# A change to a kernel

A Trainium2 kernel in raw Bass. Each change is traced through the code before it is run; then its result is given, and at the end why.

## The inputs

From the reference program:

~~~python
kernel_name = 'mk_flamingo_gated_d1_seqx_r4_ab7b42'
~~~

The reference program's inputs, by name, type and shape:

~~~text
x: float32 [4, 512, 1024]
ctx_4096: float32 [4, 64, 1024]
mask_BxSxS2_ff0: float32 [4, 512, 64]
g_xattn: float32 [1]
g_ffn: float32 [1]
L0_xattn_wq: float32 [1024, 4096]
L0_xattn_wk: float32 [1024, 1024]
L0_xattn_wv: float32 [1024, 1024]
L0_xattn_wo: float32 [4096, 1024]
L0_ffn_weight: float32 [1024, 1024]
L0_ffn_bias: float32 [1024]
L0_ffn_gate_w: float32 [8, 1024]
L0_ffn_in_channel_scale: float32 [8, 1024]
L0_ffn_out_channel_scale: float32 [8, 1024]
~~~

## The kernel

This version passes the check below. Parts that the changes do not touch are left out, as marked.

~~~python
from contextlib import ExitStack
import concourse.bass as bass
import numpy as np
from concourse import mybir
ALU = mybir.AluOpType
ACT = mybir.ActivationFunctionType
AX = mybir.AxisListType
F32 = mybir.dt.float32
F32R = mybir.dt.float32r
P = 128
B, S, D = 4, 512, 1024
SK = 64
HQ, HKV, DK = 32, 8, 128
E = 8
EPS = 1e-5
T = B * S
KT = D // P
HP = HQ // 2
HALF = DK // 2
TT = S // P
CTX = B * SK
GP = HKV // 2
NLN = T // P
PB = 2
NQ = 4
QW = D // NQ
BT = 256
NB = T // BT
WO_BUFS = 4
EARLY_SLOTS = 5
KEPT_SLOTS = 13
BLK = 32
NBLK = S // BLK
SOFTMAX_STEPS = 7
R = 4 * E
STRIP = 32
STRIPS = P // STRIP
def wait(eng, semaphore, count):
    if isinstance(count, int) and count <= 0:
        return
    eng.wait_ge(semaphore, count)
def three(pe, out, hi, lo, rhs_hi, rhs_lo, first, last, **kw):
    pe.matmul(out, hi, rhs_hi, start=first, stop=False, **kw)
    pe.matmul(out, hi, rhs_lo, start=False, stop=False, **kw)
    return pe.matmul(out, lo, rhs_hi, start=False, stop=last, **kw)
def prepare(nc, a, scratch, x_hi, x_lo, w_raw, w_hi, w_lo, ident):
    NU = 2 * HKV
    UNITS = NU + 2
    KH = KT // 2
    XB = 3
    with ExitStack() as ctx:
        def sb(name, shape, dt=F32):
            return ctx.enter_context(nc.sbuf_tensor(name, shape, dt))
        def sem(name):
            return ctx.enter_context(nc.semaphore(name))
        ctx_raw = sb("ctx_raw", [P, KT, CTX])
        ctx_hi = sb("ctx_hi", [P, KT, CTX], F32R)
        ctx_lo = sb("ctx_lo", [P, KT, CTX], F32R)
        spare_raw = ctx_raw[:].rearrange("p k t -> p (k t)").rearrange("p (i k n) -> p i k n", i=2, n=P)
        x_in = sb("x_in", [P, XB, D])
        xn = sb("xn", [P, 2, D])
        k_rot = sb("k_rot", [P, 4, CTX])
        v_hi = sb("v_hi", [P, 2, CTX], F32R)
        v_lo = sb("v_lo", [P, 2, CTX], F32R)
        cos_k = sb("cos_k", [P, CTX])
        sin_k = sb("sin_k", [P, CTX])
        stats = sb("stats", [P, 2, 2, 6])
        mean_var = sb("mean_var", [P, 2, 2])
        var_eps = sb("var_eps", [P, 2])
        rstd = sb("rstd", [P, 2])
        mean_rstd = sb("mean_rstd", [P, 2])
        shift = sb("shift", [P, 2])
        minus_half = sb("minus_half", [P, 1])
        minus_one = sb("minus_one", [P, 1])
        kv_ps = [ctx.enter_context(nc.psum_tensor(f"kv_ps{i}", [P, 512], F32)) for i in range(4)]
        xt_ps = [ctx.enter_context(nc.psum_tensor(f"xt_ps{i}", [P, 4, P], F32)) for i in range(4)]
        ident_in = sem("ident_in")
        tables_in = sem("tables_in")
        ctx_in = [sem(f"ctx_in{h}") for h in range(2)]
        ctx_hi_ready = sem("ctx_hi_ready")
        ctx_lo_ready = sem("ctx_lo_ready")
        w_in = [sem(f"kw_in{i}") for i in range(4)]
        w_hi_ready = sem("kw_hi_ready")
        w_lo_ready = sem("kw_lo_ready")
        kv_done = sem("kv_done")
        k_read = sem("k_read")
        k_roped = sem("k_roped")
        k_stored = sem("k_stored")
        v_hi_ready = sem("v_hi_ready")
        v_lo_ready = sem("v_lo_ready")
        v_stored = [sem(f"v_stored{i}") for i in range(2)]
        x_in_sem = [sem(f"x_in_sem{i}") for i in range(XB)]
        constants_ready = sem("constants_ready")
        stats_ready = sem("stats_ready")
        mean_ready = sem("mean_ready")
        var_ready = sem("var_ready")
        rstd_ready = sem("rstd_ready")
        mean_rstd_ready = sem("mean_rstd_ready")
        shift_ready = sem("shift_ready")
        xn_ready = sem("xn_ready")
        xt_ready = sem("xt_ready")
        x_hi_ready = sem("x_hi_ready")
        x_lo_ready = sem("x_lo_ready")
        block = ctx.enter_context(nc.Block())
        def raw(n):
            return w_raw[:, n % 2] if n % 4 < 2 else spare_raw[:, n % 2]
        def half(h):
            return slice(h * KH, (h + 1) * KH)
        @block.sync
        def _(sp):
            def load_unit(n):
                if n >= 4:
                    sp.wait_ge(w_lo_ready, 2 * (n - 3))
                elif n >= 2:
                    sp.wait_ge(ctx_lo_ready, 2)
                sp.dma_start(raw(n), a["wkv"][n] if n < NU else a["wq"][0, n - NU]).then_inc(w_in[n % 4], 16)
            def load_x(i):
                wait(sp, xn_ready, i - XB + 1)
                sp.dma_start(x_in[:, i % XB], a["x"][i * P:(i + 1) * P, :]).then_inc(x_in_sem[i % XB], 16)
            for h in range(2):
                src = a["ctx_t"].rearrange("(k p) t -> p k t", p=P)[:, half(h)]
                sp.dma_start(ctx_raw[:, half(h)], src).then_inc(ctx_in[h], 16)
                if h == 0:
                    load_unit(0)
                    load_x(0)
            load_unit(1)
            load_x(1)
            load_x(2)
            for n in range(2, UNITS):
                load_unit(n)
                if n + 1 < NLN:
                    load_x(n + 1)
        @block.tensor
        def _(pe):
            for n in range(NU + 1):
                if n < NU:
                    if n >= 4 + HKV:
                        pe.wait_ge(v_lo_ready, n - 4 - HKV + 1)
                    elif n >= 4:
                        pe.wait_ge(k_read, (n - 4) // 2 + 1)
                    for h in range(2):
                        if n == 0:
                            pe.wait_ge(ctx_hi_ready, h + 1)
                            pe.wait_ge(ctx_lo_ready, h + 1)
                        pe.wait_ge(w_hi_ready, 2 * n + h + 1)
                        pe.wait_ge(w_lo_ready, 2 * n + h + 1)
                        for k in range(h * KH, (h + 1) * KH):
                            last = three(pe, kv_ps[n % 4][:, 0:CTX], w_hi[:, n % 2, k, :], w_lo[:, n % 2, k, :],
                                         ctx_hi[:, k, :], ctx_lo[:, k, :], k == 0, k == KT - 1)
                        last.then_inc(kv_done, 1)
                if n >= 1:
                    i = n - 1
                    if i == 0:
                        pe.wait_ge(ident_in, 16)
                    pe.wait_ge(xn_ready, i + 1)
                    wait(pe, x_lo_ready, i - 1)
                    for k in range(KT):
                        last = pe.transpose(xt_ps[2 * (i % 2) + k // 4][:, k % 4, :],
                                            xn[:, i % 2, k * P:(k + 1) * P], ident[:])
                    last.then_inc(xt_ready, 1)
        @block.scalar
        def _(act):
            def split_unit(n):
                act.wait_ge(w_in[n % 4], 16 * (n // 4 + 1))
                for h in range(2):
                    wait(act, kv_done, 2 * (n - 2) + h + 1)
                    nc.scalar.copy(w_hi[:, n % 2, half(h)], raw(n)[:, half(h)]).then_inc(w_hi_ready, 1)
            def normalise(i):
                act.wait_ge(shift_ready, i + 1)
                wait(act, xt_ready, i - 1)
                nc.scalar.activation(xn[:, i % 2], x_in[:, i % XB], ACT.Identity, bias=shift[:, i % 2:i % 2 + 1],
                                     scale=rstd[:, i % 2:i % 2 + 1]).then_inc(xn_ready, 1)
            def value_high(g):
                act.wait_ge(kv_done, 2 * (g + HKV) + 2)
                wait(act, v_stored[g % 2], 32 * (g // 2))
                nc.scalar.copy(v_hi[:, g % 2], kv_ps[g % 4][:, 0:CTX]).then_inc(v_hi_ready, 1)
            def turned(i):
                act.wait_ge(xt_ready, i + 1)
                for j in range(2):
                    last = nc.scalar.copy(x_hi[:, 4 * j:4 * j + 4, i * P:(i + 1) * P], xt_ps[2 * (i % 2) + j][:])
                last.then_inc(x_hi_ready, 1)
            def store_keys(gp):
                act.wait_ge(k_roped, gp + 1)
                for c in range(2):
                    act.dma_start(scratch["keys"][c, gp * P:(gp + 1) * P, :], k_rot[:, 2 * c, :]).then_inc(k_stored, 16)
            def store_values(g):
                act.wait_ge(v_lo_ready, g + 1)
                for c, part in enumerate((v_hi, v_lo)):
                    act.dma_start(scratch["values"][c, g], part[:, g % 2].bitcast(F32)).then_inc(v_stored[g % 2], 16)
            act.dma_start(ident[:], a["ident"]).then_inc(ident_in, 16)
            act.dma_start(cos_k[:], a["cos_k"]).then_inc(tables_in, 16)
            act.dma_start(sin_k[:], a["sin_k"]).then_inc(tables_in, 16)
            for h in range(2):
                act.wait_ge(ctx_in[h], 16)
                nc.scalar.copy(ctx_hi[:, half(h)], ctx_raw[:, half(h)]).then_inc(ctx_hi_ready, 1)
            for n in range(NU + 2):
                split_unit(n)
                if n < NLN:
                    normalise(n)
                if HKV <= n - 1 < NU:
                    value_high(n - 1 - HKV)
                if n >= 2:
                    turned(n - 2)
                if 0 <= n - 2 < HKV and (n - 2) % 2 == 1:
                    store_keys((n - 2) // 2)
                if n - 2 >= HKV:
                    store_values(n - 2 - HKV)
            act.wait_ge(k_stored, 32 * GP)
            for i in range(2):
                act.wait_ge(v_stored[i], 32 * HKV // 2)
        @block.gpsimd
        def _(pool):
            def reciprocal_deviation(i):
                at = (slice(None), slice(i % 2, i % 2 + 1))
                pool.wait_ge(var_ready, i + 1)
                wait(pool, xn_ready, i - 1)
                nc.gpsimd.tensor_tensor(rstd[at], var_eps[at], minus_half[:], ALU.pow).then_inc(rstd_ready, 1)
                pool.wait_ge(rstd_ready, i + 1)
                nc.gpsimd.tensor_tensor(mean_rstd[at], mean_var[:, i % 2, 0:1], rstd[at], ALU.mult).then_inc(mean_rstd_ready, 1)
                pool.wait_ge(mean_rstd_ready, i + 1)
                nc.gpsimd.tensor_tensor(shift[at], mean_rstd[at], minus_one[:], ALU.mult).then_inc(shift_ready, 1)
            nc.gpsimd.memset(minus_half[:], -0.5)
            nc.gpsimd.memset(minus_one[:], -1.0).then_inc(constants_ready, 1)
            pool.wait_ge(constants_ready, 1)
            reciprocal_deviation(0)
            for n in range(UNITS):
                for h in range(2):
                    pool.wait_ge(w_hi_ready, 2 * n + h + 1)
                    nc.gpsimd.tensor_tensor(w_lo[:, n % 2, half(h)], raw(n)[:, half(h)], w_hi[:, n % 2, half(h)].bitcast(F32),
                                            ALU.subtract).then_inc(w_lo_ready, 1)
                if n + 1 < NLN:
                    reciprocal_deviation(n + 1)
        @block.vector
        def _(dve):
            def statistics(i):
                dve.wait_ge(x_in_sem[i % XB], 16 * (i // XB + 1))
                for j in range(2):
                    last = nc.vector.bn_stats(stats[:, i % 2, j, :], x_in[:, i % XB, j * 512:(j + 1) * 512])
                last.then_inc(stats_ready, 1)
                dve.wait_ge(stats_ready, i + 1)
                wait(dve, shift_ready, i - 1)
                nc.vector.bn_aggr(mean_var[:, i % 2, :], stats[:, i % 2]).then_inc(mean_ready, 1)
                dve.wait_ge(mean_ready, i + 1)
                nc.vector.tensor_scalar(var_eps[:, i % 2:i % 2 + 1], mean_var[:, i % 2, 1:2], EPS, None,
                                        ALU.add).then_inc(var_ready, 1)
            def rotate(gp):
                k1, k2 = kv_ps[(2 * gp) % 4][:, 0:CTX], kv_ps[(2 * gp + 1) % 4][:, 0:CTX]
                dve.wait_ge(kv_done, 2 * (2 * gp + 2))
                wait(dve, k_stored, 32 * gp)
                nc.vector.tensor_tensor(k_rot[:, 0], k1, cos_k[:], ALU.mult)
                nc.vector.tensor_tensor(k_rot[:, 1], k2, sin_k[:], ALU.mult)
                nc.vector.tensor_tensor(k_rot[:, 2], k2, cos_k[:], ALU.mult)
                nc.vector.tensor_tensor(k_rot[:, 3], k1, sin_k[:], ALU.mult).then_inc(k_read, 1)
                dve.wait_ge(k_read, gp + 1)
                nc.vector.tensor_tensor(k_rot[:, 0], k_rot[:, 0], k_rot[:, 1], ALU.subtract)
                nc.vector.tensor_tensor(k_rot[:, 2], k_rot[:, 2], k_rot[:, 3], ALU.add).then_inc(k_roped, 1)
            def value_low(g):
                dve.wait_ge(v_hi_ready, g + 1)
                wait(dve, v_stored[g % 2], 32 * (g // 2))
                nc.vector.tensor_tensor(v_lo[:, g % 2], kv_ps[g % 4][:, 0:CTX], v_hi[:, g % 2].bitcast(F32),
                                        ALU.subtract).then_inc(v_lo_ready, 1)
            def turned_low(i):
                dve.wait_ge(x_hi_ready, i + 1)
                for j in range(2):
                    at = (slice(None), slice(4 * j, 4 * j + 4), slice(i * P, (i + 1) * P))
                    last = nc.vector.tensor_tensor(x_lo[at], xt_ps[2 * (i % 2) + j][:], x_hi[at].bitcast(F32), ALU.subtract)
                last.then_inc(x_lo_ready, 1)
            statistics(0)
            for h in range(2):
                dve.wait_ge(ctx_hi_ready, h + 1)
                nc.vector.tensor_tensor(ctx_lo[:, half(h)], ctx_raw[:, half(h)], ctx_hi[:, half(h)].bitcast(F32),
                                        ALU.subtract).then_inc(ctx_lo_ready, 1)
            dve.wait_ge(tables_in, 32)
            for n in range(NU + 2):
                if n + 1 < NLN:
                    statistics(n + 1)
                if 0 <= n - 1 < HKV and (n - 1) % 2 == 1:
                    rotate((n - 1) // 2)
                if HKV <= n - 1 < NU:
                    value_low(n - 1 - HKV)
                if n >= 2:
                    turned_low(n - 2)
def load_wo(sp, a, wo_raw, wo_in, q, hp):
    return sp.dma_start(wo_raw[:, hp % WO_BUFS], a["wo"][bass.ds(q, 1), hp].rearrange("o p h n -> p (o h) n")
                        ).then_inc(wo_in[hp % WO_BUFS], 16)
def rows_block(rows, i):
    return rows.rearrange("(i n p) d -> i p n d", p=P, n=BT // P)[bass.ds(i, 1)].rearrange("o p n d -> p (o n) d")
def attend_and_finish(nc, a, scratch, until_heads, x_hi, x_lo, w_raw, w_hi, w_lo, ident, out):
    NBUF = WO_BUFS
    VW_AHEAD, WO_AHEAD = 2, 5
    VW_EARLY = 3
    VW_BANKS = 2
    NACC = 4
    TILES = PB * TT
    PAIRS = B // PB
    QUARTERS = PAIRS * NQ
    NT = BT // P
    NC = NT * 2
    HW = D // 2
    NW = 4
    STEPS = NC * KT
    STEPS_G = 2 * B
    HEAD_STEPS = HKV * STEPS_G
    LAST_G = HKV - 1
    with ExitStack() as ctx:
        def sem(name):
            return ctx.enter_context(nc.semaphore(name))
        with ExitStack() as heads:
            def sb(name, shape, dt=F32):
                return heads.enter_context(nc.sbuf_tensor(name, shape, dt))
            key_raw = sb("key_raw", [P, 2, B, SK])
            key_hi = sb("key_hi", [P, 2, B, P], F32R)
            key_lo = sb("key_lo", [P, 2, B, P], F32R)
            cos_q = sb("cos_q", [P, S])
            sin_q = sb("sin_q", [P, S])
            mask = sb("mask", [P, B, S])
            prod = sb("prod", [P, 2, S])
            rot = sb("rot", [P, 2, S])
            q_hi = sb("q_hi", [P, 2, S], F32R)
            q_lo = sb("q_lo", [P, 2, S], F32R)
            masked = sb("masked", [P, S])
            shifted = sb("shifted", [P, NBLK, BLK])
            probs = sb("probs", [P, NBLK, BLK])
            part_max = sb("part_max", [P, NBLK])
            part_sum = sb("part_sum", [P, NBLK])
            row_max = sb("row_max", [P, NBLK])
            row_sum = sb("row_sum", [P, NBLK])
            row_inv = sb("row_inv", [P, NBLK])
            pt = sb("pt", [P, S])
            pt_hi = sb("pt_hi", [P, 2, S], F32R)
            pt_lo = sb("pt_lo", [P, 2, S], F32R)
        def sb(name, shape, dt=F32):
            return ctx.enter_context(nc.sbuf_tensor(name, shape, dt))
        banks = [ctx.enter_context(nc.psum_tensor(f"bank{i}", [P, 512], F32)) for i in range(8)]
        q_ps, st_ps, rope_ps = banks[0:4], banks[4], banks[6]
        s_ps = banks[5][:].rearrange("p (n k) -> p n k", k=BLK)
        part_ps = banks[7][:, 0:2 * NBLK].rearrange("p (c n) -> p c n", c=2)
        p_left = sb("p_left", [P, HP - KEPT_SLOTS, 2, PB * S], F32R)
        vt_left = sb("vt_left", [P, 2, HKV, P], F32R)
        until_heads.close()
        def pieces(stack, name, plain=()):
            found = [{}, {}]
            for part in range(2):
                for at in reversed(range(2 * KT)):
                    dtype = F32 if (at, part) in plain else F32R
                    found[part][at] = stack.enter_context(nc.sbuf_tensor(f"{name}_{part}_{at}", [P, PB * S], dtype, side="right"))
            return found
        def piece_of(n):
            return 2 * (n + KT - EARLY_SLOTS) if n < EARLY_SLOTS else 2 * (n - EARLY_SLOTS) + 1
        with ExitStack() as project:
            in_project = pieces(project, "project")
        p_hi, p_lo = ([p_left[:, n - KEPT_SLOTS, part] if n >= KEPT_SLOTS else in_project[part][piece_of(n)][:] for n in range(HP)]
                      for part in range(2))
        vt_hi, vt_lo = ([in_project[part][0][:].rearrange("p (g t) -> p g t", t=P), vt_left[:, part]] for part in range(2))
        vw_hi, vw_lo = ([in_project[part][2 + 2 * (i // 2)][:, i % 2 * PB * QW:(i % 2 + 1) * PB * QW].rearrange("p (b w) -> p b w", w=QW)
                         for i in range(NBUF)] for part in range(2))
        wo_raw, wo_hi, wo_lo = (w[:].rearrange("p c k n -> p (c k n)").rearrange("p (i h n) -> p i h n", i=WO_BUFS, h=2)
                                for w in (w_raw, w_hi, w_lo))
        rows = sb("rows", [P, NT, D])
        last_rows = sb("last_rows", [P, NC, HW])
        x1 = [rows[:], w_raw[:].rearrange("p c k n -> p (c k n)").rearrange("p (n d) -> p n d", d=D)]
        x_q = last_rows[:].rearrange("p c w -> p (c w)").rearrange("p (t w) -> p t w", w=QW)
        y = last_rows
        gate_x = sb("gate_x", [P, 1])
        gate_f = sb("gate_f", [P, 1])
        tanh_x = sb("tanh_x", [P, 1])
        tanh_f = sb("tanh_f", [P, 1])
        minus_if_lo = sb("minus_if_lo", [R, 1])
        gate_w = sb("gate_w", [P, KT, STRIP])
        strip_sum = sb("strip_sum", [P, E])
        logits_t = sb("logits_t", [P, BT])
        stats = sb("ffn_stats", [P, NT, 2, 6])
        mean_var = sb("ffn_mean_var", [P, NT, 2])
        var_eps = sb("ffn_var_eps", [P, NT])
        rstd = sb("ffn_rstd", [P, NT])
        shift = sb("ffn_shift", [P, NT])
        minus_half = sb("ffn_minus_half", [P, NT])
        minus_one = sb("ffn_minus_one", [P, NT])
        r_max = sb("r_max", [P, NT])
        r_sum = sb("r_sum", [P, NT])
        r_inv = sb("r_inv", [P, NT])
        routing = sb("routing", [P, NT, E])
        r_stack = sb("r_stack", [P, NT, 4, E], F32R)
        SIGN_SLOT, X1B_SLOT = 7, 11
        plain = {(0, 0), (0, 1), (piece_of(3), 0)} | {(piece_of(n), part) for n in (0, 1, 4, X1B_SLOT, X1B_SLOT + 1) for part in range(2)}
        in_feed = pieces(ctx, "feed", plain)
        def slot_piece(n, part):
            return p_left[:, n - KEPT_SLOTS, part] if n >= KEPT_SLOTS else in_feed[part][piece_of(n)][:]
        def by_channel(n):
            return [slot_piece(n, part).rearrange("p (k t) -> p k t", t=BT) for part in range(2)]
        x1n = [slot_piece(0, t) for t in range(NT)]
        x1n_t = by_channel(1)
        scale_stack = [slot_piece(2, n) for n in range(2)]
        bias = slot_piece(3, 0)
        r_stack_t = slot_piece(3, 1)[:, 0:2 * BT].rearrange("p (n t) -> p n t", t=BT)
        xs = by_channel(4)
        xs_hi, xs_lo = [by_channel(5), by_channel(13)], [by_channel(6), by_channel(14)]
        w_sign = [slot_piece(SIGN_SLOT + k // 2, k % 2) for k in range(KT)]
        x1b = [[slot_piece(X1B_SLOT + j, t) for t in range(NT)] for j in range(2)]
        scale_raw = [in_feed[part][0][:] for part in range(2)]
        out_scale, y_part = (part.rearrange("p (c w) -> p c w", c=2) for part in scale_raw)
        vw_ps = [banks[i][:].rearrange("p (h w) -> p h w", h=2) for i in range(VW_BANKS)]
        acc_ps = [banks[i][:].rearrange("p (n w) -> p n w", n=2) for i in (2, 3, 6, 4)]
        wk_first = [banks[5], banks[7], banks[5], banks[7]]
        wk_later = [banks[5], banks[0], banks[1], banks[6]]
        f_ps = [banks[2], banks[4]]
        o_ps = banks[3]
        r_ps = banks[7]
        r_logits, r_exp, r_probs = (r_ps[:, BT + n * NT * E:BT + (n + 1) * NT * E].rearrange("p (t e) -> p t e", e=E) for n in range(3))
        consts_in = sem("att_consts_in")
        w_in = [sem(f"w_in{c}") for c in range(2)]
        w_hi_ready = sem("w_hi_ready")
        w_lo_ready = sem("w_lo_ready")
        key_zeroed = sem("key_zeroed")
        key_in = sem("key_in")
        key_hi_ready = sem("key_hi_ready")
        key_lo_ready = sem("key_lo_ready")
        q_done = sem("q_done")
        prod_ready = sem("prod_ready")
        rot_ready = sem("rot_ready")
        q_hi_ready = sem("q_hi_ready")
        q_lo_ready = sem("q_lo_ready")
        st_done = sem("st_done")
        masked_ready = sem("masked_ready")
        softmax_step = sem("softmax_step")
        shifted_ready = sem("shifted_ready")
        exps_ready = sem("exps_ready")
        inv_ready = sem("inv_ready")
        probs_ready = sem("probs_ready")
        pt_ready = sem("pt_ready")
        pt_hi_ready = sem("pt_hi_ready")
        pt_lo_ready = sem("pt_lo_ready")
        pt_stored = [sem(f"pt_stored{i}") for i in range(2)]
        p_in = [sem(f"p_in{i}") for i in range(HP)]
        wo_in = [sem(f"wo_in{i}") for i in range(WO_BUFS)]
        gate_in = sem("gate_x_in")
        small_in = sem("small_in")
        gates_ready = sem("gates_ready")
        vt_in = [sem(f"vt_in{pair}") for pair in range(PAIRS)]
        wo_hi_ready = sem("wo_hi_ready")
        wo_lo_ready = sem("wo_lo_ready")
        vw_done = sem("vw_done")
        vw_hi_ready = sem("vw_hi_ready")
        vw_lo_ready = sem("vw_lo_ready")
        av_done = sem("av_done")
        acc_done = sem("acc_done")
        x_q_in = sem("x_q_in")
        x1_ready = sem("x1_q_ready")
        x1_stored = sem("x1_stored")
        x1_in = [sem(f"x1_in{i}") for i in range(2)]
        sign_raw_in = [sem(f"sign_raw_in{i}") for i in range(2)]
        sign_ready = sem("sign_ready")
        sign_stored = [sem(f"sign_stored{i}") for i in range(2)]
        sign_in = [sem(f"sign_in{k}") for k in range(KT)]
        scales_in = sem("scales_in")
        scales_step = sem("scales_step")
        stack_ready = sem("stack_ready")
        bias_in = sem("bias_in")
        bias_ready = sem("bias_ready")
        zeroed = sem("zeroed")
        half_ready = sem("ffn_half_ready")
        stats_ready = sem("ffn_stats_ready")
        mean_ready = sem("ffn_mean_ready")
        var_ready = sem("ffn_var_ready")
        rstd_ready = sem("ffn_rstd_ready")
        mean_scaled = sem("ffn_mean_scaled")
        shift_ready = sem("ffn_shift_ready")
        x1n_ready = sem("x1n_ready")
        x1b_ready = sem("x1b_ready")
        tb_done = sem("tb_done")
        x1n_t_ready = sem("x1n_t_ready")
        logits_done = sem("logits_done")
        logits_copied = sem("logits_copied")
# ... lines 474 to 495 left out
        def own_block(part, h):
            return part[h * HALF:(h + 1) * HALF, :, :, h * SK:(h + 1) * SK]
        def raw_keys(h):
            return key_raw[h * HALF:(h + 1) * HALF]
        def over_key_heads(eng, step):
            for j in range(STEPS_G):
                step(0, j)
            with eng.Fori(1, LAST_G) as g:
                for j in range(STEPS_G):
                    step(g, j)
            for j in range(STEPS_G):
                step(LAST_G, j)
        def begun(g, j):
            return g * STEPS_G + j >= 0 if isinstance(g, int) else True
        def final(g, j):
            return isinstance(g, int) and g == LAST_G and j == STEPS_G - 1
        def over_quarters(eng, quarter):
            quarter(0, 0, (0, 1))
            with eng.Fori(1, NQ - 1) as q:
                quarter(0, q, (0, q + 1))
            quarter(0, NQ - 1, (1, 0))
            quarter(1, 0, (1, 1))
            with eng.Fori(1, NQ - 1) as q:
                quarter(1, q, (1, q + 1))
            quarter(1, NQ - 1, None)
        def own_quarter(part, pair, q):
            return part.rearrange("(r c p) (q w) -> r q p c w", p=P, c=TILES, w=QW)[pair][bass.ds(q, 1)].rearrange("o p c w -> p (o c) w")
        def place(pair, q, hp):
            return (pair * NQ + q) * HP + hp
        def opening(pair, q):
            return isinstance(q, int) and pair == 0 and q == 0
        def slot_free(eng, hp):
            eng.wait_ge(av_done, place(PAIRS - 1, NQ - 1, hp) + 1)
        def has(i, lag):
            return 0 <= i - lag < NB if isinstance(i, int) else True
        def over_blocks(eng, slot):
            slot(1, 1)
            with eng.Fori(1, NB // 2 - 1) as g:
                slot(2 * g, 0)
                slot(2 * g + 1, 1)
            for i in range(NB - 2, NB + 1):
                slot(i, i % 2)
        def wk(i, m):
            return (wk_first if isinstance(i, int) and i == 0 else wk_later)[m]
        def of_m(pieces, m):
            return pieces[m // 2][:, 2 * (m % 2):2 * (m % 2) + 2, :]
        def x1_loads(i):
            return 16 * (i // 2 + 1)
        @block.sync
        def _(sp):
            def load_w(hp, c):
                wait(sp, w_lo_ready, 2 * (hp - 2) + c + 1)
                sp.dma_start(w_raw[:, c], a["wq"][bass.ds(hp, 1), c].rearrange("o p k n -> p (o k) n")).then_inc(w_in[c], 16)
            def load_keys(g):
                wait(sp, key_lo_ready, 2 * g)
                for c in range(2):
                    for h in range(2):
                        src = scratch["keys"][c].rearrange("(g f) t -> g f t", f=HALF)[bass.ds(g, 1)]
                        sp.dma_start(key_raw[h * HALF:(h + 1) * HALF, c],
                                     src.rearrange("o f (b s) -> (o f) b s", b=B)).then_inc(key_in, 16)
            def store_probs(g, j):
                u, i = STEPS_G * g + j, j % 2
                hp, b = 2 * g + j // B, j % B
                wait(sp, pt_hi_ready, u + 1)
                wait(sp, pt_lo_ready, u + 1)
                for n, part in enumerate((pt_hi, pt_lo)):
                    dst = scratch["probs"][n][bass.ds(hp, 1), :, b * S:(b + 1) * S].rearrange("o p t -> (o p) t")
                    sp.dma_start(dst, part[:, i].bitcast(F32)).then_inc(pt_stored[i], 16)
            def load_values(pair):
                for n, part in enumerate((vt_hi, vt_lo)):
                    src = scratch["values"][n].rearrange("g p t -> p g t")[:, :, pair * P:(pair + 1) * P]
                    sp.dma_start(part[pair].bitcast(F32), src).then_inc(vt_in[pair], 16)
            def load_probs(pair, hp):
                for n, part in enumerate((p_hi, p_lo)):
                    src = scratch["probs"][n, hp, :, pair * PB * S:(pair + 1) * PB * S]
                    sp.dma_start(part[hp].bitcast(F32), src).then_inc(p_in[hp], 16)
            def first_probs(hp):
                for parity in range(2):
                    sp.wait_ge(pt_stored[parity], 32 * (2 * hp + 1))
                load_probs(0, hp)
            def first_wo(hp):
                wait(sp, wo_lo_ready, hp - NBUF + 1)
                load_wo(sp, a, wo_raw, wo_in, 0, hp)
# ... lines 579 to 597 left out
            def replace_probs(hp):
                sp.wait_ge(av_done, place(0, NQ - 1, hp) + 1)
                load_probs(1, hp)
            def load_x(pair, q):
                wait(sp, x1_stored, 16 * (pair * NQ + q))
                sp.dma_start(x_q, own_quarter(a["x"], pair, q)).then_inc(x_q_in, 16)
            def store_x1(pair, q):
                sp.wait_ge(x1_ready, NACC * (pair * NQ + q + 1))
                sp.dma_start(own_quarter(scratch["x1"], pair, q), x_q).then_inc(x1_stored, 16)
            STORE_AT, LOAD_AT = 7, 11
            def quarter(pair, q, earlier, probs_of=None, last=False):
                for hp in range(HP):
# ... lines 610 to 613 left out
                    if hp == LOAD_AT:
                        load_x(pair, q)
                    if probs_of is not None and hp in probs_of:
                        replace_probs(probs_of[hp])
                    if last and hp == 0:
                        for i in range(2):
                            sp.wait_ge(sign_stored[i], 16 * KT // 2)
                        sp.dma_start(x1[0], rows_block(scratch["x1"], 0)).then_inc(x1_in[0], 16)
                    if last and hp == 11:
                        slot_free(sp, 1)
# ... lines 624 to 660 left out
            first_wo(14)
            load_x(0, 0)
            first_wo(15)
            load_values(1)
            for part, name in ((minus_if_lo, "minus_if_lo"), (gate_w, "gate_t"), (strip_sum, "strip_sum")):
                sp.dma_start(part[:], a[name]).then_inc(small_in, 16)
            LAG = 8
# ... lines 668 to 674 left out
            for k in range(KT):
                slot_free(sp, SIGN_SLOT + k // 2)
                sp.dma_start(w_sign[k].bitcast(F32), scratch["signs"][k]).then_inc(sign_in[k], 16)
                if k == 1:
                    sp.dma_start(bias, a["bias"]).then_inc(bias_in, 16)
                if k == 3:
                    sp.wait_ge(wo_lo_ready, QUARTERS * HP)
                    sp.dma_start(x1[1], rows_block(scratch["x1"], 1)).then_inc(x1_in[1], 16)
            store_x1(1, NQ - 1)
            def load(i, j):
                sp.wait_ge(x1n_ready, i - 1)
                sp.wait_ge(x1b_ready, i - 1)
                sp.dma_start(x1[j], rows_block(scratch["x1"], i)).then_inc(x1_in[j], 16)
            def slot(i, j):
                if has(i, -2):
                    load(i + 2, j)
                if has(i, 1):
                    for c in range(NC):
                        sp.wait_ge(y_ready, NC * (i - 1) + c + 1)
                        dst = out.rearrange("(i n p) (h w) -> i n h p w", p=P, n=NT, h=2)[bass.ds(i - 1, 1), c // 2, c % 2]
                        sp.dma_start(dst.rearrange("o p w -> (o p) w"), y[:, c]).then_inc(y_stored[c], 16)
# ... lines 696 to 701 left out
        def _(pe):
# ... lines 703 to 730 left out
            def step(g, j):
                queries(g, j, 0, range(KT))
                queries(g, j, 1, range(KT // 2))
                if begun(g, j - 1):
                    scores(g, j - 1)
                if final(g, j):
                    pe.wait_ge(prod_ready, 2 * (HEAD_STEPS - 1))
                    values_wo(0, 0, 0)
                    values_wo(0, 0, 1)
                queries(g, j, 1, range(KT // 2, KT))
# ... lines 741 to 777 left out
            def products(i, j, steps):
                for step in steps:
# ... lines 780 to 788 left out
                    if isinstance(i, int) and i == 0 and c == 0:
                        pe.wait_ge(sign_in[k], 16)
                    for n, part in enumerate((xs_hi, xs_lo)):
                        last = pe.matmul(f_ps[c % 2][:], part[j][k // 4][:, k % 4, t * P:(t + 1) * P], w_sign[k][:, h * HW:(h + 1) * HW],
                                         start=(k == 0 and n == 0), stop=(k == KT - 1 and n == 1))
# ... lines 794 to 806 left out
            def router_logits(i):
                pe.wait_ge(x1n_t_ready, NW * (i + 1))
                wait(pe, r_stack_t_ready, i)
                for k in range(KT):
                    strip = k % STRIPS
                    last = pe.matmul(r_ps[strip * STRIP:(strip + 1) * STRIP, 0:BT], gate_w[:, k, :], x1n_t[k // 4][:, k % 4, :],
                                     start=k < STRIPS, stop=k >= KT - STRIPS)
                last.then_inc(logits_done, 1)
            def turn_logits(i):
                pe.wait_ge(logits_copied, i + 1)
                for t in range(NT):
                    last = pe.matmul(r_ps[:, BT + t * E:BT + (t + 1) * E], logits_t[:, t * P:(t + 1) * P], strip_sum[:],
                                     start=True, stop=True)
                last.then_inc(lt_done, 1)
            def turn_routing(i):
                pe.wait_ge(r_stack_ready, i + 1)
                for t in range(NT):
                    last = pe.transpose(r_ps[0:R, t * P:(t + 1) * P], r_stack[:, t].rearrange("p n e -> p (n e)").bitcast(F32), ident[:])
                last.then_inc(rt_done, 1)
            def in_scales(i, j, ms):
                pe.wait_ge(r_stack_t_ready, i + 1)
                for m in ms:
                    if isinstance(i, int) and i == 0:
                        wait(pe, xs_ready, m - 1)
                    for k in (2 * m, 2 * m + 1):
                        last = pe.matmul(wk(i, m)[:, k % 2 * BT:(k % 2 + 1) * BT], scale_stack[0][:, k * P:(k + 1) * P],
                                         r_stack_t[:, j, :], start=True, stop=True)
                    last.then_inc(is_done, 1)
# ... lines 835 to 866 left out
                def some_products(first, count):
                    if has(i, 1):
                        products(i - 1, 1 - j, range(first, first + count))
# ... lines 870 to 889 left out
        def _(act):
            def split_w(hp, c):
                act.wait_ge(w_in[c], 16 * hp)
                wait(act, q_done, 2 * B * hp - 1 + c)
                nc.scalar.copy(w_hi[:, c], w_raw[:, c]).then_inc(w_hi_ready, 1)
            def query_high(g, j):
                u = STEPS_G * g + j
                for c in range(2):
                    act.wait_ge(rot_ready, 2 * u + 1 + c)
                    wait(act, st_done, u)
                    nc.scalar.copy(q_hi[:, c], rot[:, c]).then_inc(q_hi_ready, 1)
            def exponentials(g, j):
                act.wait_ge(shifted_ready, STEPS_G * g + j + 1)
                nc.scalar.activation(shifted[:], shifted[:], ACT.Exp).then_inc(exps_ready, 1)
            def turned_high(g, j):
                u, i = STEPS_G * g + j, j % 2
                act.wait_ge(pt_ready, u + 1)
                wait(act, pt_stored[i], 32 * (4 * g + j // 2))
                nc.scalar.copy(pt_hi[:, i], pt[:]).then_inc(pt_hi_ready, 1)
# ... lines 909 to 954 left out
            def split_vw(pair, q, hp):
                n, i = place(pair, q, hp), hp % NBUF
                act.wait_ge(vw_done, n + 1)
                wait(act, av_done, n - NBUF + 1)
                for b in range(PB):
                    for h in range(2):
                        done = nc.scalar.copy(vw_hi[i][h * SK:(h + 1) * SK, b, :], vw_ps[hp % VW_BANKS][b * SK:(b + 1) * SK, h, :])
                done.then_inc(vw_hi_ready, 1)
            def sign(k):
                act.wait_ge(sign_raw_in[k % 2], 16 * (k // 2 + 1))
                nc.scalar.activation(rows[:, k % 2], rows[:, k % 2], ACT.Sign).then_inc(sign_ready, 1)
            def load_sign_raw(k):
                wait(act, sign_stored[k % 2], 16 * (k // 2))
                act.dma_start(rows[:, k % 2], a["weight_t"][k * P:(k + 1) * P, :]).then_inc(sign_raw_in[k % 2], 16)
            def store_sign(k):
                act.wait_ge(sign_ready, k + 1)
                act.dma_start(scratch["signs"][k], rows[:, k % 2]).then_inc(sign_stored[k % 2], 16)
            def signs(at):
                if at == 0:
# ... lines 974 to 981 left out
            def copy_out_scales(i, c):
                act.wait_ge(os_done, NC * i + c + 1)
                wait(act, y_part_ready, NC * i + c - 1)
                nc.scalar.copy(out_scale[:, c % 2], o_ps[:]).then_inc(os_copied, 1)
            def normalise(i, j, t):
                if t == 0:
                    act.wait_ge(shift_ready, i + 1)
                    wait(act, tb_done, NW * i)
                done = nc.scalar.activation(x1n[t], x1[j][:, t], ACT.Identity, bias=shift[:, t:t + 1], scale=rstd[:, t:t + 1])
                if t == NT - 1:
                    done.then_inc(x1n_ready, 1)
            def turned(i, m):
                act.wait_ge(tb_done, NW * i + m + 1)
                nc.scalar.copy(of_m(x1n_t, m), wk(i, m)[:].rearrange("p (k t) -> p k t", k=2)).then_inc(x1n_t_ready, 1)
            def copy_logits(i):
                act.wait_ge(logits_done, i + 1)
                wait(act, lt_done, i)
                nc.scalar.copy(logits_t[:], r_ps[:, 0:BT]).then_inc(logits_copied, 1)
            def routing_exp(i):
                act.wait_ge(r_shift_ready, i + 1)
                nc.scalar.activation(r_exp, routing[:], ACT.Exp).then_inc(r_exp_ready, 1)
            def copy_routing(i, j):
                act.wait_ge(rt_done, i + 1)
                wait(act, os_done, NC * (i - 1))
                nc.scalar.copy(r_stack_t[0:R, j, :], r_ps[0:R, 0:BT]).then_inc(r_stack_t_ready, 1)
            def high(i, j, m):
                act.wait_ge(xs_ready, NW * i + m + 1)
                nc.scalar.copy(of_m(xs_hi[j], m), of_m(xs, m)).then_inc(xs_hi_ready, 1)
# ... lines 1010 to 1093 left out
            def split_w(hp, c):
                pool.wait_ge(w_hi_ready, 2 * (hp - 1) + c + 1)
                nc.gpsimd.tensor_tensor(w_lo[:, c], w_raw[:, c], w_hi[:, c].bitcast(F32), ALU.subtract).then_inc(w_lo_ready, 1)
            def query_low(g, j):
                u = STEPS_G * g + j
                for c in range(2):
                    pool.wait_ge(q_hi_ready, 2 * u + 1 + c)
                    nc.gpsimd.tensor_tensor(q_lo[:, c], rot[:, c], q_hi[:, c].bitcast(F32),
                                            ALU.subtract).then_inc(q_lo_ready, 1)
            def turned_low(g, j):
                u, i = STEPS_G * g + j, j % 2
                pool.wait_ge(pt_hi_ready, u + 1)
                wait(pool, pt_stored[i], 32 * (4 * g + j // 2))
                nc.gpsimd.tensor_tensor(pt_lo[:, i], pt[:], pt_hi[:, i].bitcast(F32), ALU.subtract).then_inc(pt_lo_ready, 1)
            def over_sums(g, j):
                u = STEPS_G * g + j
                pool.wait_ge(inv_ready, u + 1)
                wait(pool, pt_ready, u)
                nc.gpsimd.tensor_tensor(probs[:], shifted[:], row_inv[:].unsqueeze(2).to_broadcast([P, NBLK, BLK]),
                                        ALU.mult).then_inc(probs_ready, 1)
# ... lines 1114 to 1135 left out
            def deviation(i):
                pool.wait_ge(var_ready, i + 1)
                wait(pool, x1n_ready, i)
                nc.gpsimd.tensor_tensor(rstd[:], var_eps[:], minus_half[:], ALU.pow).then_inc(rstd_ready, 1)
                pool.wait_ge(rstd_ready, i + 1)
                nc.gpsimd.tensor_tensor(shift[:], mean_var[:, :, 0], rstd[:], ALU.mult).then_inc(mean_scaled, 1)
                pool.wait_ge(mean_scaled, i + 1)
                nc.gpsimd.tensor_tensor(shift[:], shift[:], minus_one[:], ALU.mult).then_inc(shift_ready, 1)
            def with_bias(i, j):
                wait(pool, y_ready, NC * (i - 1))
                pool.wait_ge(x1_in[j], x1_loads(i))
                for t in range(NT):
                    done = nc.gpsimd.tensor_tensor(x1b[j][t], x1[j][:, t], bias, ALU.add)
                done.then_inc(x1b_ready, 1)
            def add(i, j, c):
                t, h = c // 2, c % 2
                pool.wait_ge(y_part_ready, NC * i + c + 1)
                pool.wait_ge(x1b_ready, i + 1)
                wait(pool, y_stored[c], 16 * i)
                nc.gpsimd.tensor_tensor(y[:, c], y_part[:, c % 2], x1b[j][t][:, h * HW:(h + 1) * HW], ALU.add).then_inc(y_ready, 1)
            def split_low(pair, q, hp):
                i = hp % NBUF
                pool.wait_ge(wo_hi_ready, place(pair, q, hp) + 1)
                nc.gpsimd.tensor_tensor(wo_lo[:, i], wo_raw[:, i], wo_hi[:, i].bitcast(F32), ALU.subtract).then_inc(wo_lo_ready, 1)
# ... lines 1160 to 1203 left out
        def _(dve):
            def both_halves(out, part, moved, op):
                for quarter in range(P // BLK):
                    here, there = (slice(n * BLK, (n + 1) * BLK) for n in (quarter, quarter ^ 1))
                    done = nc.vector.tensor_tensor(out[here], part[here], moved[there], op)
                return done
# ... lines 1210 to 1224 left out
            def add_mask(g, j):
                dve.wait_ge(st_done, STEPS_G * g + j + 1)
                nc.vector.tensor_tensor(masked[:], st_ps[:], mask[:, j % B], ALU.add).then_inc(masked_ready, 1)
            def turn_scores(g, j):
                u = STEPS_G * g + j
                dve.wait_ge(masked_ready, u + 1)
                nc.vector.transpose(s_ps.rearrange("p n k -> p (n k)"), masked[:]).then_inc(softmax_step, 1)
# ... lines 1232 to 1243 left out
            def turn_probs(g, j):
                u = STEPS_G * g + j
                dve.wait_ge(probs_ready, u + 1)
                wait(dve, pt_hi_ready, u)
                wait(dve, pt_lo_ready, u)
                nc.vector.transpose(pt[:], probs[:].rearrange("p n k -> p (n k)")).then_inc(pt_ready, 1)
# ... lines 1250 to 1293 left out
            def rows_done(pair, q, bank):
                if bank < NACC - 1:
                    dve.wait_ge(acc_done, (NACC - 1) * (pair * NQ + q) + bank + 1)
                else:
                    dve.wait_ge(av_done, HP * (pair * NQ + q + 1))
                at = (slice(None), slice(2 * bank, 2 * bank + 2))
                nc.vector.scalar_tensor_tensor(out=x_q[at], in0=acc_ps[bank], scalar=tanh_x[:, 0:1], in1=x_q[at],
                                               op0=ALU.mult, op1=ALU.add).then_inc(x1_ready, 1)
            def statistics(i, j):
                dve.wait_ge(x1_in[j], x1_loads(i))
                wait(dve, mean_ready, i)
                for t in range(NT):
                    for h in range(2):
                        done = nc.vector.bn_stats(stats[:, t, h, :], x1[j][:, t, h * HW:(h + 1) * HW])
                done.then_inc(stats_ready, 1)
            def statistics_done(i):
                dve.wait_ge(stats_ready, i + 1)
                wait(dve, shift_ready, i)
            def mean_variance(i):
                for t in range(NT):
                    done = nc.vector.bn_aggr(mean_var[:, t, :], stats[:, t])
                done.then_inc(mean_ready, 1)
                dve.wait_ge(mean_ready, i + 1)
                nc.vector.tensor_scalar(var_eps[:], mean_var[:, :, 1], EPS, None, ALU.add).then_inc(var_ready, 1)
            def shifted_logits(i):
                dve.wait_ge(lt_done, i + 1)
                nc.vector.tensor_reduce(r_max[:], r_logits, AX.X, ALU.max).then_inc(r_max_ready, 1)
                dve.wait_ge(r_max_ready, i + 1)
                nc.vector.tensor_tensor(routing[:], r_logits, r_max[:].unsqueeze(2).to_broadcast([P, NT, E]),
                                        ALU.subtract).then_inc(r_shift_ready, 1)
# ... lines 1324 to 1338 left out
            def scaled_input(i, m):
                dve.wait_ge(is_done, NW * i + m + 1)
                wait(dve, xs_lo_ready, NW * (i - 1) + m + 1)
                nc.vector.tensor_tensor(of_m(xs, m), wk(i, m)[:].rearrange("p (k t) -> p k t", k=2), of_m(x1n_t, m), ALU.mult).then_inc(xs_ready, 1)
            def low(i, j, m):
                dve.wait_ge(xs_hi_ready, NW * i + m + 1)
                nc.vector.tensor_tensor(of_m(xs_lo[j], m), of_m(xs, m), of_m(xs_hi[j], m).bitcast(F32), ALU.subtract).then_inc(xs_lo_ready, 1)
            def scaled(i, c):
                dve.wait_ge(f_done, NC * i + c + 1)
                dve.wait_ge(os_copied, NC * i + c + 1)
                wait(dve, y_ready, NC * i + c - 1)
                nc.vector.tensor_tensor(y_part[:, c % 2], f_ps[c % 2][:], out_scale[:, c % 2], ALU.mult).then_inc(y_part_ready, 1)
            def first_block(hp):
                if hp == 0:
                    statistics(0, 0)
                elif hp == 1:
                    statistics_done(0)
# ... lines 1356 to 1388 left out
                elif hp == 14:
                    statistics(1, 1)
                    statistics_done(1)
                    mean_variance(1)
# ... lines 1393 to 1435 left out
            def slot(i, j):
                if has(i, -1):
                    statistics(i + 1, 1 - j)
                    statistics_done(i + 1)
                if has(i, 1):
# ... lines 1441 to 1460 left out
_OUT = ((B, S, D), "float32")
def build(nc, a, out):
    scratch = {
        "keys": nc.dram_tensor("keys_scratch", (2, HKV * HALF, CTX), F32, kind="Internal").ap(),
        "values": nc.dram_tensor("values_scratch", (2, HKV, P, CTX), F32, kind="Internal").ap(),
        "probs": nc.dram_tensor("probs_scratch", (2, HP, P, T), F32, kind="Internal").ap(),
        "signs": nc.dram_tensor("signs_scratch", (KT, P, D), F32, kind="Internal").ap(),
        "x1": nc.dram_tensor("x1_scratch", (T, D), F32, kind="Internal").ap(),
    }
    with ExitStack() as kept:
        ident = kept.enter_context(nc.sbuf_tensor("ident", [P, P], F32))
        w_raw = kept.enter_context(nc.sbuf_tensor("w_raw", [P, 2, KT, P], F32))
        w_hi, w_lo = (kept.enter_context(nc.sbuf_tensor(name, [P, 2, KT, P], F32R, side="right")) for name in ("w_hi", "w_lo"))
        with ExitStack() as until_heads:
            x_hi, x_lo = (until_heads.enter_context(nc.sbuf_tensor(name, [P, KT, T], F32R, side="right")) for name in ("x_hi", "x_lo"))
            prepare(nc, a, scratch, x_hi, x_lo, w_raw, w_hi, w_lo, ident)
            attend_and_finish(nc, a, scratch, until_heads, x_hi, x_lo, w_raw, w_hi, w_lo, ident, out)
def constants():
    inv_freq = (np.float32(1.0) / np.float32(10000.0) ** (np.arange(0, DK, 2, dtype=np.float32) / np.float32(DK)))
# ... lines 1480 to 1484 left out
    return {
        "minus_if_lo": -(row // E % 2 == 1).astype(np.float32)[:, None], "strip_sum": np.tile(np.eye(STRIP, E, dtype=np.float32), (STRIPS, 1)),
        "ident": np.eye(P, dtype=np.float32), "cos_q": cos, "sin_q": sin,
        "cos_k": np.tile(cos[:, :SK] * scale, (1, B)), "sin_k": np.tile(sin[:, :SK] * scale, (1, B)),
    }
def laid_out(x, ctx_4096, mask_BxSxS2_ff0, g_xattn, g_ffn, L0_xattn_wq, L0_xattn_wk, L0_xattn_wv, L0_xattn_wo,
             L0_ffn_weight, L0_ffn_bias, L0_ffn_gate_w, L0_ffn_in_channel_scale, L0_ffn_out_channel_scale):
    n = np.asarray
    wk = n(L0_xattn_wk).reshape(KT, P, GP, 2, 2, HALF).transpose(2, 4, 1, 0, 3, 5).reshape(HKV, P, KT, P)
    wv = n(L0_xattn_wv).reshape(KT, P, HKV, P).transpose(2, 1, 0, 3)
    return {
        "x": n(x).reshape(T, D),
        "ctx_t": n(ctx_4096).reshape(CTX, D).T,
        "mask": np.tile(n(mask_BxSxS2_ff0).transpose(2, 0, 1), (2, 1, 1)),
# ... lines 1499 to 1505 left out
        "scales": np.stack([np.tile(n(s), (4, 1)) for s in (L0_ffn_in_channel_scale, L0_ffn_out_channel_scale)], 1),
    }
def kernel(**inputs):
# ... lines 1509 to 1512 left out
    for name, value in (laid_out(**inputs) | constants()).items():
        value = np.ascontiguousarray(value)
        arrays[f"in_{name}"] = value
        aps[name] = nc.dram_tensor(f"in_{name}", value.shape, mybir.dt.from_np(value.dtype), kind="ExternalInput").ap()
    out = nc.dram_tensor("out_y", (T, D), F32, kind="ExternalOutput").ap()
# ... lines 1518 to 1521 left out
~~~

## The check

Each version is built for the chip and then run in the instruction-level simulator with its race detector on. The run must end, and the outputs must be finite and agree with the reference within bounds. A version can fail by a data race, a semaphore race, a deadlock, NaN or inf, wrong values, a read of memory that it has not written, or a refusal by the build. The simulator fills memory that was never written with NaN and refuses most reads of bytes that still belong to an earlier tile. The race detector takes semaphore waits and drains, with what follows from them, as order. Queue order serves between TensorE's matmuls and transposes, except in the row-tile case below; on another engine it does not order a compute instruction's write after an earlier compute instruction's read, whatever the distance. It also counts as data races, when nothing orders them, two engines on one PSUM bank and 32-partition quadrant, reads included; two matmuls from different row tiles of one tiling mode into one bank and quadrant; and two Pool instructions in which different Q7 cores both read or both write the same 16 partitions, the cores being counted from each operand's start partition. A wait on an engine's compute instruction covers its earlier compute instructions. Most reads of SBUF or PSUM bytes last written under another tensor's name are refused, padding included.

## Change 1, to the kernel above

~~~diff
--- before.py
+++ after.py
@@ -48,6 +48,7 @@
     UNITS = NU + 2
     KH = KT // 2
     XB = 3
+    KEYS_AT, VALUES_AT = 4, HKV + 3
     with ExitStack() as ctx:
         def sb(name, shape, dt=F32):
             return ctx.enter_context(nc.sbuf_tensor(name, shape, dt))
@@ -117,12 +118,20 @@
             def load_x(i):
                 wait(sp, xn_ready, i - XB + 1)
                 sp.dma_start(x_in[:, i % XB], a["x"][i * P:(i + 1) * P, :]).then_inc(x_in_sem[i % XB], 16)
+            def store_keys(gp):
+                sp.wait_ge(k_roped, gp + 1)
+                for c in range(2):
+                    sp.dma_start(scratch["keys"][c, gp * P:(gp + 1) * P, :], k_rot[:, 2 * c, :]).then_inc(k_stored, 16)
+            def store_values(g):
+                sp.wait_ge(v_lo_ready, g + 1)
+                for c, part in enumerate((v_hi, v_lo)):
+                    sp.dma_start(scratch["values"][c, g], part[:, g % 2].bitcast(F32)).then_inc(v_stored[g % 2], 16)
             for h in range(2):
                 src = a["ctx_t"].rearrange("(k p) t -> p k t", p=P)[:, half(h)]
                 sp.dma_start(ctx_raw[:, half(h)], src).then_inc(ctx_in[h], 16)
                 if h == 0:
                     load_unit(0)
-                    load_x(0)
+            load_x(0)
             load_unit(1)
             load_x(1)
             load_x(2)
@@ -130,6 +139,15 @@
                 load_unit(n)
                 if n + 1 < NLN:
                     load_x(n + 1)
+                if n >= KEYS_AT and n % 2 == 0 and (n - KEYS_AT) // 2 < GP:
+                    store_keys((n - KEYS_AT) // 2)
+                if n >= VALUES_AT:
+                    store_values(n - VALUES_AT)
+            for g in range(UNITS - VALUES_AT, HKV):
+                store_values(g)
+            sp.wait_ge(k_stored, 32 * GP)
+            for i in range(2):
+                sp.wait_ge(v_stored[i], 32 * HKV // 2)
         @block.tensor
         def _(pe):
             for n in range(NU + 1):
@@ -179,35 +197,23 @@
                 for j in range(2):
                     last = nc.scalar.copy(x_hi[:, 4 * j:4 * j + 4, i * P:(i + 1) * P], xt_ps[2 * (i % 2) + j][:])
                 last.then_inc(x_hi_ready, 1)
-            def store_keys(gp):
-                act.wait_ge(k_roped, gp + 1)
-                for c in range(2):
-                    act.dma_start(scratch["keys"][c, gp * P:(gp + 1) * P, :], k_rot[:, 2 * c, :]).then_inc(k_stored, 16)
-            def store_values(g):
-                act.wait_ge(v_lo_ready, g + 1)
-                for c, part in enumerate((v_hi, v_lo)):
-                    act.dma_start(scratch["values"][c, g], part[:, g % 2].bitcast(F32)).then_inc(v_stored[g % 2], 16)
             act.dma_start(ident[:], a["ident"]).then_inc(ident_in, 16)
             act.dma_start(cos_k[:], a["cos_k"]).then_inc(tables_in, 16)
             act.dma_start(sin_k[:], a["sin_k"]).then_inc(tables_in, 16)
             for h in range(2):
                 act.wait_ge(ctx_in[h], 16)
                 nc.scalar.copy(ctx_hi[:, half(h)], ctx_raw[:, half(h)]).then_inc(ctx_hi_ready, 1)
+                if h == 0:
+                    split_unit(0)
             for n in range(NU + 2):
-                split_unit(n)
+                if n + 1 < UNITS:
+                    split_unit(n + 1)
                 if n < NLN:
                     normalise(n)
                 if HKV <= n - 1 < NU:
                     value_high(n - 1 - HKV)
                 if n >= 2:
                     turned(n - 2)
-                if 0 <= n - 2 < HKV and (n - 2) % 2 == 1:
-                    store_keys((n - 2) // 2)
-                if n - 2 >= HKV:
-                    store_values(n - 2 - HKV)
-            act.wait_ge(k_stored, 32 * GP)
-            for i in range(2):
-                act.wait_ge(v_stored[i], 32 * HKV // 2)
         @block.gpsimd
         def _(pool):
             def reciprocal_deviation(i):
@@ -222,12 +228,13 @@
             nc.gpsimd.memset(minus_half[:], -0.5)
             nc.gpsimd.memset(minus_one[:], -1.0).then_inc(constants_ready, 1)
             pool.wait_ge(constants_ready, 1)
-            reciprocal_deviation(0)
             for n in range(UNITS):
                 for h in range(2):
                     pool.wait_ge(w_hi_ready, 2 * n + h + 1)
                     nc.gpsimd.tensor_tensor(w_lo[:, n % 2, half(h)], raw(n)[:, half(h)], w_hi[:, n % 2, half(h)].bitcast(F32),
                                             ALU.subtract).then_inc(w_lo_ready, 1)
+                if n == 0:
+                    reciprocal_deviation(0)
                 if n + 1 < NLN:
                     reciprocal_deviation(n + 1)
         @block.vector
@@ -265,11 +272,11 @@
                     at = (slice(None), slice(4 * j, 4 * j + 4), slice(i * P, (i + 1) * P))
                     last = nc.vector.tensor_tensor(x_lo[at], xt_ps[2 * (i % 2) + j][:], x_hi[at].bitcast(F32), ALU.subtract)
                 last.then_inc(x_lo_ready, 1)
-            statistics(0)
             for h in range(2):
                 dve.wait_ge(ctx_hi_ready, h + 1)
                 nc.vector.tensor_tensor(ctx_lo[:, half(h)], ctx_raw[:, half(h)], ctx_hi[:, half(h)].bitcast(F32),
                                         ALU.subtract).then_inc(ctx_lo_ready, 1)
+            statistics(0)
             dve.wait_ge(tables_in, 32)
             for n in range(NU + 2):
                 if n + 1 < NLN:
~~~

### Trace

1. Hunks in order.
   - Constants `KEYS_AT, VALUES_AT = 4, HKV + 3`, so 4 and 11.
   - SP gains `store_keys` and `store_values`: they touch k_rot, v_hi, v_lo, scratch keys and values, k_roped, v_lo_ready, k_stored, v_stored.
   - `load_x(0)` moves behind the second ctx half (x_in slot 0).
   - The SP loop gets the stores, a tail for g = 7, and the final waits on k_stored and v_stored.
   - ACT loses the stores and those waits. `split_unit(0)` goes between the two ctx copies, and the loop calls `split_unit(n + 1)` (w_hi, w_in, kv_done, w_hi_ready).
   - Pool: `reciprocal_deviation(0)` follows the w_lo of unit 0.
   - DVE: `statistics(0)` follows the ctx_lo subtractions.

2. Coverage of the stores. NU = 16, UNITS = 18, GP = 4. Keys are stored at n = 4, 6, 8, 10 for gp 0 to 3; n = 12 gives gp 4, stopped by `< GP`. Values are stored at n = 11 to 17 for g 0 to 6, and `range(UNITS - VALUES_AT, HKV)` = range(7, 8) adds g 7. Increments total k_stored 4·32 = 128 and each v_stored 4·32 = 128. The final waits are 128 and 32·8//2 = 128, so they are met exactly. Every transfer is the former one on another HWDGE queue, SBUF to DRAM with no cast (`bitcast(F32)`).

3. Coverage of the splits. Unit 0 comes before the loop; n = 0 to 16 gives units 1 to 17; n = 17 is stopped by `n + 1 < UNITS`. w_hi_ready ends at 36 in unit order, which the Pool waits `2 * n + h + 1` need.

4. Does an earlier split overwrite w_hi still in use? `wait(act, kv_done, 2 * (n - 2) + h + 1)` stays inside split_unit. For unit 5 half 0 it is kv_done ≥ 7, that is unit 3 half 0 finished. That matmul half waited on w_lo_ready 7, so Pool's read of the same w_hi half is covered too. Pool rewrites w_lo only after w_hi_ready of the new unit, behind the same kv_done. Closed.

5. Start-up. SP issues ctx half 0, unit 0, ctx half 1, x0, unit 1, x1, x2 with no positive wait, since xn_ready for i ≤ 2 is ≤ 0. ACT copies half 0, splits unit 0 after w_in[0] ≥ 16, copies half 1, splits unit 1 with no kv_done wait, then waits shift_ready ≥ 1. DVE does both ctx_lo halves, then statistics(0), giving var_ready 1. Pool needs w_hi_ready 2 for unit 0, already given, then runs reciprocal_deviation(0), giving shift_ready 1. It then runs reciprocal_deviation(1), needing var_ready 2 from DVE's n = 0; its xn_ready wait is 0. None of these leads back to ACT's normalise(0). PE unit 0 needs ctx_hi, ctx_lo and w_lo, all reached. No cycle.

6. Does load_unit(2), which writes spare_raw over ctx_raw, still follow every reader? It waits ctx_lo_ready ≥ 2; both DVE subtractions waited on the ACT copies through ctx_hi_ready. `split_unit(0)` reads w_raw only. Ordered.

7. Does ACT being one split ahead starve SP or Pool in a middle trip? Take ACT n = 6: split_unit(7) needs load_unit(7) and kv_done 11 and 12, unit 5.
   - load_unit(7) lies behind SP n = 6: load_unit(6) wants w_lo_ready 6 (unit 2), load_x(7) wants xn_ready 5 (normalise(4), ACT n = 4), and store_keys(1) wants k_roped 2.
   - rotate(1) is at DVE n = 4. It needs kv_done 8 (unit 3) and k_stored 32, store_keys(0) at SP n = 4, which needs k_roped 1 from DVE n = 2. statistics(5) just before it needs x5, loaded at SP n = 4 ahead of store_keys(0), and shift_ready 4 from Pool n = 2.
   - The prior DVE trip, n = 3, has turned_low(1), needing ACT's turned(1) at n = 3.
   - PE unit 5 needs k_read 1, rotate(0), and earlier transposes through i = 3, needing normalise(3) and x_lo_ready 2 (turned at ACT n = 3).
   All lie in earlier ACT trips. Closed.

8. The same for general gp: rotate(gp) at DVE n = 2gp+2 waits for store_keys(gp−1) at SP n = 2gp+2, whose k_roped came from DVE n = 2gp. The loads ahead of it want w_lo of unit 2gp−2 and normalise(2gp), after split 2gp+1 with unit 2gp−1 done. For gp = 3: w_lo of unit 4, normalise(6), split 7, unit 5. Unit 5 needs rotate(0) only. No cycle.

9. Values phase. store_values(g) at SP n = g+11 wants value_low(g), DVE n = g+9, which wants value_high(g), ACT n = g+9. Is ACT's split_unit(g+10) blocked by the SP stores? load_unit(g+10) precedes store_values(g−1) in its iteration and follows only store_values(g−2), whose value_high ran at ACT n = g+7. For g = 4: split 14 needs load_unit(14), after store_values(2), after ACT n = 11. kv_done of unit 12 needs v_lo_ready 1 and PE's transposes through i = 10, normalise(10). value_high(4) wants v_stored[0] ≥ 64, stores 0 and 2, issued at SP n = 11 and 13. Its own split 14 already implies SP passed n = 13. Closed.

10. Last trips. ACT n = 16: split 17 wants load_unit(17), behind store_values(5) at SP n = 16, value 5 from ACT n = 14; and kv_done 31 and 32, unit 15, which waits v_lo_ready 4, value 3. Then value_high(7) wants v_stored[1] ≥ 96, stores 1, 3, 5, all issued. DVE n = 16 does value_low(7) and SP issues store 7. PE n = 16 transposes i = 15, needing normalise(15) at ACT n = 15 and x_lo_ready 14, turned(13) at ACT n = 15. ACT n = 17 does turned(15). All end.

11. Pool at n runs reciprocal_deviation(n+1) needing DVE n's statistics. DVE's previous trip needs ACT n−1, whose split(n) precedes Pool's own unit n wait, and whose normalise(n−1) uses Pool n−2. At n = 10, ACT 9 needs shift from Pool 8. Closed.

12. Semaphore sharing. Two DMAs of one key pair share k_stored, and the Trainium skill's DMA page warns that a partial count can be filled by a later transfer. Here the next pair is not issued until rotate(gp) has passed k_stored 32·gp, since store_keys(gp) waits on k_roped gp+1. v_stored per parity is alike: store g waits for value_low(g), which waited 32·(g//2). Each wait needs all increments issued so far. No semaphore race.

13. Data ordering. store_keys reads k_rot slots 0 and 2; k_roped sits on the second rotate result, with the first before it on the same engine, covered by the check's rule. The next rotate waits k_stored. v_lo_ready follows v_hi_ready, so both parts exist; their rewrites wait v_stored. Slots of mean_var, var_eps, rstd and shift keep their shift_ready and xn_ready waits unchanged. The x_in read by DVE reaches load_x through var_ready, shift_ready, xn_ready.

14. Removed final ACT waits: SP now holds them before its block part ends, and the following printed reader, load_keys and load_values, is SP itself, so scratch has landed. ACT's ident and table DMAs are still waited by PE and DVE.

15. No tensor is added, and PSUM readers keep their pairs: rotate before k_read, value_high before value_low, turned before turned_low. The riskiest new dependence is the SP queue holding load_unit(n+1) behind a store; `sp.wait_ge(v_lo_ready, g + 1)` at n = g+11 leaves ACT, at g+9, two trips of slack. Nothing found breaks the order, so the forecast is a pass.

Verdict before the run: it passes the check (chance of passing: 93 in 100).

### Result

The version passed the check. It also gave the right result on a Trainium2 chip.

## Why change 1 passed

A near version deadlocked:

~~~text
DeadlockException: Deadlock detected!
simulate(): machine quiescent with 24 timeline(s) still parked — deadlock:
  core 0 I-1139: parked on SemWait { wait: SyncWait { sync_type: semaphore, id: 126, ant_name: Some("var_ready"), wait_mode: sem_ge_imm, wait_value: Some(14), wait_reg: None }, receive_overhead_ns: 8 }
  core 0 I-122: parked on SemWait { wait: SyncWait { sync_type: semaphore, id: 130, ant_name: Some("xn_ready"), wait_mode: sem_ge_imm, wait_value: Some(13), wait_reg: None }, receive_overhead_ns: 0 }
[cut]
~~~

From that version to this one:

~~~diff
--- before.py
+++ after.py
@@ -49,5 +49,5 @@
     KH = KT // 2
     XB = 3
-    KEYS_AT, VALUES_AT = 6, HKV + 7
+    KEYS_AT, VALUES_AT = 4, HKV + 3
     with ExitStack() as ctx:
         def sb(name, shape, dt=F32):
~~~

The place most exposed is the value stores on the SP queue. `value_high(2)`, at ACT n = 11, waits for `v_stored[0]` to reach 32, which only `store_values(0)` supplies. In the passing version `VALUES_AT` is 11, so SP reaches that store at n = 11. The last `load_x` before it is `load_x(12)`, which needs `xn_ready` 10 from `normalise(9)` at ACT n = 9. ACT gets there before it blocks.

The near version has `VALUES_AT` 15. SP must first pass `load_x(15)` at n = 14, which waits for `xn_ready` 13, the value parked in the message. `normalise(12)` gives it at ACT n = 12, but ACT stands at `value_high(2)` in n = 11, waiting for the store behind that load. DVE likely stands in `value_low(2)` at n = 11, so `statistics(13)` never runs; this fits Pool's parked `var_ready` 14. I-122 is likely SP, as the message names no engine.

The other constant, `KEYS_AT` 6, does not close this cycle: the last load before `store_keys(0)`, `load_x(7)`, needs `normalise(4)`, which no key store gates. That setting alone is not run.

The rule comes from the code and is confirmed by the message: an issuing queue stops at its first unmet wait, so a store must not sit behind a load that needs the store's result.

The trace in hindsight. Steps 9 and 10 decided it: they matched `value_high` to the stores it waits for, and step 9 placed "stores 0 and 2, issued at SP n = 11 and 13" correctly. Step 8 followed the loads in front of the key stores, including `normalise(2gp)`, but step 9 did not do this for the values: `load_x(14)`, ahead of `store_values(2)`, needs `xn_ready` 12 from `normalise(11)`, which ACT passes in time. That wait kind is the one that hung the near version. Step 15 named loads held behind a store as the riskiest; the near fault was a store held behind a load. The run settles the start-up order and the last trips as traced.

To carry over. When stores move onto a queue that also issues loads, find for each store the waits of the loads ahead of it, and check that none needs an instruction queued behind a wait for that store.
